# A change to a kernel

A Trainium2 kernel in raw Bass. Each change is traced through the code before it is run; then its result is given, and at the end why.

## The inputs

From the reference program:

~~~python
kernel_name = 'mk_early_fusion_d2_tok_img1024_r4_685913'
~~~

The reference program's inputs, by name, type and shape:

~~~text
x: float32 [16, 3, 96, 96]
txt: float32 [16, 128, 256]
L0_tok_cls_token: float32 [1, 1, 256]
L0_tok_cls_pos_embedding: float32 [1, 1, 256]
L0_tok_ln1_g: float32 [768]
L0_tok_ln1_b: float32 [768]
L0_tok_W: float32 [768, 256]
L0_tok_bias: float32 [256]
L0_tok_ln2_g: float32 [256]
L0_tok_ln2_b: float32 [256]
L0_attn_W_in: float32 [256, 560]
L0_attn_b_in: float32 [560]
L0_attn_A_log: float32 [16]
L0_attn_W_out: float32 [256, 256]
L0_attn_b_out: float32 [256]
L0_ffn_macro_w: float32 [256, 4]
L0_ffn_micro_w: float32 [4, 256, 2]
L0_ffn_gate_w: float32 [8, 256, 512]
L0_ffn_up_w: float32 [8, 256, 512]
L0_ffn_down_w: float32 [8, 512, 256]
L1_attn_Wq: float32 [256, 256]
L1_attn_bq: float32 [256]
L1_attn_Wk: float32 [256, 256]
L1_attn_bk: float32 [256]
L1_attn_Wv: float32 [256, 256]
L1_attn_bv: float32 [256]
L1_attn_Wf: float32 [256, 256]
L1_attn_bf: float32 [256]
L1_ffn_w1: float32 [4, 256, 1024]
L1_ffn_b1: float32 [4, 1024]
L1_ffn_w2: float32 [4, 1024, 256]
L1_ffn_b2: float32 [4, 256]
L1_ffn_wr: float32 [256, 4]
L1_ffn_br: float32 [4]
~~~

## The kernel

This version passes the check below. Parts that the changes do not touch are left out, as marked.

~~~python
from contextlib import ExitStack
import numpy as np
import concourse.bass as bass
from concourse import mybir
F32 = mybir.dt.float32
BF16 = mybir.dt.bfloat16
F16 = mybir.dt.float16
I32 = mybir.dt.int32
U32 = mybir.dt.uint32
ALU = mybir.AluOpType
ACT = mybir.ActivationFunctionType
AX = mybir.AxisListType.X
AXS = [mybir.AxisListType.X, mybir.AxisListType.XY]
P = 128
BATCH, TEXT, D = 16, 128, 256
# ... lines 16 to 26 left out
NT = BATCH + IT
# ... lines 28 to 32 left out
G0, E0, F0 = 4, 2, 512
SLOT0 = (BATCH * SEQ + G0 * (P - 1)) // P
W0N = 2 * KC * F0 + (F0 // P) * D
E1, F1, TOPK = 4, 1024, 2
# ... lines 37 to 44 left out
W1W = E1 * W1N
PAY0 = D + E0
PAY1 = D + E1
# ... lines 48 to 59 left out
XW0 = G0 * E0 * W0N
CW = 1024
# ... lines 62 to 64 left out
EARLY, SCANNED = 2, 11
BY_ACT = range(6, XW0 // CW)
HALVES = (0, 0, 2, 2, 1, 2, 2, 1, 2, 2, 1)
# ... lines 68 to 73 stand in the diff
class Region:
# ... lines 75 to 89 left out
class Chain:
    def __init__(self, eng, sem):
        self.eng, self.sem, self.n, self.loop = eng, sem, 0, None
    def link(self, ins):
        ins.then_inc(self.sem, 1)
        if self.loop is None:
            self.n += 1
            self.eng.wait_ge(self.sem, self.n)
        else:
            self.loop[1] += 1
            self.eng.wait_ge(self.sem, self.loop[0] * self.loop[2] + (self.n + self.loop[1]))
    def begin(self, i, per):
        self.loop = [i, 0, per]
    def end(self, trips):
        assert self.loop[1] == self.loop[2], self.loop
        self.n += trips * self.loop[2]
        self.loop = None
# ... lines 107 to 118 left out
def known(i, value):
    return isinstance(i, int) and i == value
# ... lines 121 to 130 left out
def build(nc, txt, patches, wtok, cols, rows_a, consts, pe_table, wsmall, w0, wattn, rows_f, w1, wsmall1,
          b2rows, out):
    with ExitStack() as ctx:
        def sb(name, shape, dt=F32):
            return ctx.enter_context(nc.sbuf_tensor(name, shape, dt))
        def sem(name):
            return ctx.enter_context(nc.semaphore(name))
        h = sb("h", [P, NT, D])
        XW, YW = G0 * E0 * W0N, 16800
        X = sb("X", [P, XW])
        Y = sb("Y", [P, YW])
        stage = sb("stage", [P, 2, CW])
# ... lines 143 to 155 left out
        ra = sb("ra", [P, 12, NT])
        rb = sb("rb", [P, 12, NT])
        rc = sb("rc", [P, 12, NT])
        oh = sb("oh", [P, TOPK, 4, NT])
# ... lines 160 to 165 left out
        gates = sb("gates", [P, TOPK, NT])
        posf = sb("posf", [P, TOPK, NT])
        pos = sb("pos", [P, TOPK, NT], I32)
        minus = rc[:, 2 * TOPK:3 * TOPK, :]
        low7 = rc[:, 0:TOPK, :].bitcast(I32)
        high7 = rc[:, TOPK:2 * TOPK, :].bitcast(I32)
        tok = stats.rearrange("p t a b -> p (t a b)")[:, 0:3 * SLOT1].rearrange("p (i s) -> p i s", i=3)
# ... lines 173 to 179 stand in the diff
        xs1 = nc.dram_tensor("xs1", [TOKENS, PAY1], F32).ap()
# ... lines 181 to 188 left out
        k_reset = cst[:, at:at + 4 * NT]; at += 4 * NT
# ... lines 190 to 194 left out
        k_row, k_patch, k_class = (cst[:, at + i:at + i + 1] for i in range(3))
        c_g1, c_b1 = ccols[:, 0:6], ccols[:, 6:12]
        c_bz, c_bq, c_bk = ccols[:, 12:14], ccols[:, 14:16], ccols[:, 16:18]
        c_bcd, c_alog, c_nega = ccols[0:96, 18:19], ccols[0:96, 19:20], ccols[0:96, 20:21]
# ... lines 199 to 207 left out
        GS = SB * SEQ
        sB, sC, sD, sA = (rs.take([GS]) for _ in range(4))
# ... lines 210 to 216 left out
        pay = Region(Y, YW, pay_at).take([NT, PAY0])
        pT = ry.take([2, PC, IPAD])
        wox = ry.take([KC, D + NR])
        gT = ry.take([2, KC, 2, P])
# ... lines 221 to 237 left out
        inrow0, intile0 = hots0.take([NT, P], BF16), hots0.take([NT, 3, SLOT0], BF16)
# ... lines 239 to 241 left out
        pay1 = ra1.take([NT, PAY1])
# ... lines 243 to 255 left out
        c_b1c = small1[:, 4 * KC:4 * KC + (F1 // P) * E1]
        c_br = small1[:, NSM1 - E1:NSM1]
        gb1 = rl.take([(F1 // P) * E1])
        gbh, gbl = rl.take([(F1 // P) * E1], F16), rl.take([(F1 // P) * E1], F16)
# ... lines 260 to 285 left out
        inrow1, intile1 = early.take([TOPK * NT, P], BF16), early.take([TOPK * NT, 3, SLOT1], BF16)
# ... lines 287 to 325 left out
        w0_split = sem("w0_split")
        w0_loaded = [sem(f"w0_loaded{i}") for i in range(XW // CW // 2)]
# ... lines 328 to 333 stand in the diff
        nega_ready = sem("nega_ready")
# ... lines 335 to 338 left out
        tok_added = sem("tok_added")
# ... lines 340 to 348 stand in the diff
        g_ready = sem("g_ready")
# ... lines 350 to 353 left out
        w_high = sem("w_high")
        stats_ready = sem("stats_ready")
        logits_ready = sem("logits_ready")
        sig_ready = sem("sig_ready")
        choice_ready = sem("choice_ready")
        count_psum = sem("count_psum")
        pay_ready = sem("pay_ready")
# ... lines 361 to 375 left out
        hot_ready = sem("hot_ready")
# ... lines 377 to 384 left out
        b2_loaded = sem("b2_loaded")
# ... lines 386 to 399 stand in the diff
        xTb_image = sem("xTb_image")
# ... lines 401 to 417 left out
        h3_added = sem("h3_added")
# ... lines 419 to 426 stand in the diff
        x1_tr = sem("x1_tr")
# ... lines 428 to 450 left out
        def store_image(engine, i):
            n = len(range(i, BATCH, PER))
            image = sum1[BATCH * P:TOKENS].rearrange("(j r) d -> j r d", r=P)[0:n, i * IMG:(i + 1) * IMG, :]
            pieces = lambda ap: ap.rearrange("b s d -> b (s d)").rearrange("b (q e) -> q b e", q=16)
            engine.dma_start(pieces(out[i:BATCH:PER, 0:IMG, :]), pieces(image)).then_inc(out_written, 16)
# ... lines 456 to 460 left out
        def pe_count(pe, done):
            pe.wait_ge(choice_ready, done + 1)
            flat = ohb.rearrange("p g t -> p (g t)")
            nc.tensor.matmul(PS[:, 7, 0:4 * NT], upper[:, :], flat, start=True, stop=True)
            nc.tensor.matmul(PS[:, 7, 128:128 + 4 * NT], onesb[:, :], flat, start=True, stop=True)\
                .then_inc(count_psum, 1)
        def row_pieces(done):
# ... lines 468 to 489 stand in the diff
        def over(ap, n):
            return ap.unsqueeze(1).broadcast_to([P, n, NT])
# ... lines 492 to 507 left out
        def sum_over(chain, out_, values):
            chain.link(nc.vector.tensor_reduce(out_, values.rearrange("p g t -> p t g"), AX, ALU.add))
# ... lines 510 to 528 left out
        def positions(dve, chain, choices, tiles, done, inrow, intile, unit):
            hot = rc[:, 0:4, :]
            odd, so, paired, moved = (sm[:, 12 + 4 * i:16 + 4 * i] for i in range(4))
            if choices == 2:
                chain.link(nc.vector.tensor_tensor(hot, oh[:, 0], oh[:, 1], ALU.add))
                chain.link(nc.vector.tensor_tensor(hot, hot, over(k_valid, 4), ALU.mult))
            else:
# ... lines 536 to 546 stand in the diff
            tl, st, sl = sm[:, 0:4], sm[:, 4:8], sm[:, 8:12]
            over_tokens = lambda ap: ap.unsqueeze(2).broadcast_to([P, 4, NT])
            chain.link(nc.vector.tensor_reduce(tl, full[:, :, unit - 1:NFULL:unit], AX, ALU.add))
# ... lines 550 to 553 left out
            if unit == 2:
# ... lines 555 to 557 left out
                chain.link(nc.vector.tensor_scalar(so, so, -1.0, float(TILES1 - 1), ALU.mult, ALU.add))
# ... lines 559 to 575 stand in the diff
            chain.link(nc.vector.tensor_copy(pos[:, 0:choices, :], slots_of))
            chain.link(nc.vector.tensor_scalar(row_of, pos[:, 0:choices, :], P - 1, None, ALU.bitwise_and))
            nc.vector.tensor_scalar(minus[:, 0:choices, :], row_of, -1.0, None, ALU.mult).then_inc(rows_known, 1)
            chain.link(nc.vector.tensor_scalar(first_of, pos[:, 0:choices, :], -P, None, ALU.bitwise_and))
            n = choices * NT
            each = lambda ap, m: ap.rearrange("p c t -> p (c t)").unsqueeze(2).broadcast_to([P, n, m])
            along = lambda ap, m: ap.unsqueeze(1).broadcast_to([P, n, m])
            chain.link(nc.vector.tensor_tensor(intile[:, :, 2, :], each(first_of, tiles), along(slot_at[:, 0:tiles], tiles),
# ... lines 584 to 590 stand in the diff
            sf, sg_ = tok[:, 0, 0:tiles], tok[:, 1, 0:SINGLES1]
# ... lines 592 to 605 left out
            dve.wait_ge(map_psum, done + 1)
# ... lines 607 to 611 left out
            dve.wait_ge(source_ready, done + 1)
# ... lines 613 to 616 left out
        def top_of(dve, e):
            dve.wait_ge(w0_split, 3 * e + 2)
            both = w0x[:, 6 * e * CW:(6 * e + 4) * CW].rearrange("p (c s n) -> p c s n", c=2, s=2)[:, :, 0, :]
            return nc.vector.tensor_reduce(tops[:, e:e + 1], both, AXS[1], ALU.max, apply_absolute_value=True)
        def top_of_half(e, half):
            at_ = e * W1N + half * CW
            return nc.vector.tensor_reduce(tops[:, 2 * e + half:2 * e + half + 1], w1h[:, at_:at_ + CW], AX, ALU.max,
                                           apply_absolute_value=True)
        def dve_bound(dve, chain, weights, bound):
# ... lines 626 to 634 stand in the diff
                chain.link(nc.vector.tensor_tensor(top, top, top, ALU.mult))
                chain.link(nc.vector.tensor_scalar(un, top, float(D * D) / 2 ** 15, 1e-20, ALU.mult, ALU.max))
# ... lines 637 to 647 stand in the diff
            return w_.rearrange("p (e n) -> p e n", n=words)[:, bass.ds(e, 1), :].rearrange("p e n -> p (e n)")
        def pe_experts0(pe):
# ... lines 650 to 653 left out
                ins.then_inc(x_tr, 1)
# ... lines 655 to 660 stand in the diff
                        off = in_w0(s * W0N + (u * KC + k) * F0)
                        for x_, at_ in ((xh, off), (xh, off + CW), (xl, off)):
# ... lines 663 to 666 left out
            def transpose_h(i, s):
                pe.wait_ge(h_ready, 2 * i + s + 1)
                for c in range(4):
                    ins = nc.tensor.transpose(PS[:, 4 + s, c * P:(c + 1) * P], hh[:, s, c * P:(c + 1) * P], k_ident)
# ... lines 671 to 676 stand in the diff
                    off = in_w0(s * W0N + 2 * KC * F0 + c * D)
                    for n, (h_, at_) in enumerate(((hTh, off), (hTh, off + CW), (hTl, off))):
# ... lines 679 to 685 left out
            def tile(i, slot, j):
# ... lines 687 to 692 left out
                if not known(i, 0):
                    last = held[1] if slot == 1 or isinstance(i, int) and held[0] == i - 1 else weights(i - 1)
# ... lines 695 to 710 left out
        def act_experts0(act):
# ... lines 712 to 715 left out
            def nonlinear(i, s):
                act.wait_ge(gate_psum, 2 * i + s + 1)
# ... lines 718 to 724 stand in the diff
# ... lines 725 to 746 left out
        def dve_experts0(dve, chain):
            def split_x(i, slot, j):
                dve.wait_ge(x_hi, i + 1)
                nc.vector.tensor_tensor(xl[:, slot].rearrange("p k r -> p (k r)"), PS[:, 7, 0:KC * P],
                                        xh[:, slot].rearrange("p k r -> p (k r)"), ALU.subtract).then_inc(x_lo, 1)
                dve.wait_ge(x_in[slot], 16 * (j + 1))
                nc.vector.tensor_copy(wall[:, bass.ds(i, 1), :], xin[:, slot:slot + 1, D:PAY0]).then_inc(x_w, 1)
# ... lines 754 to 761 left out
            def split_h(i, s):
                dve.wait_ge(hT_hi, 2 * i + s + 1)
                nc.vector.scalar_tensor_tensor(out=hTl[:, s, :, :].rearrange("p c r -> p (c r)"), in0=PS[:, 4 + s, 0:F0],
                                               scalar=hscale[:, 0:1], in1=hTh[:, s, :, :].rearrange("p c r -> p (c r)"),
                                               op0=ALU.mult, op1=ALU.subtract).then_inc(hT_lo, 1)
# ... lines 767 to 784 left out
        def pool_slots(pool, tiles, lag, gather, send):
            for n in range(tiles + lag):
                if n < tiles:
# ... lines 788 to 794 stand in the diff
                if n >= 2:
                    pool.wait_ge(x_tr, n - 1)
                    pool.wait_ge(x_w, n - 1)
# ... lines 798 to 803 stand in the diff
                    pool.wait_ge(dest_ready, 1)
                pool.wait_ge(y_copied, i + 1)
                nc.gpsimd.indirect_dma_start(
                    out=sum0, out_offset=bass.IndirectOffsetOnAxis(ap=dest[:, i:i + 1], axis=0),
                    in_=ybuf[:, i % 2, :], in_offset=None, compute_op=ALU.add).then_inc(y_out[i % 2], 16)
            pool_slots(pool, SLOT0, 3, gather, send)
        def pe_experts1(pe, meanwhile):
# ... lines 811 to 848 left out
            def tile(i, slot, j):
# ... lines 850 to 854 left out
                if not known(i, 0):
                    last = held[1] if slot == 1 or isinstance(i, int) and held[0] == i - 1 else weights(i - 1)
# ... lines 857 to 877 left out
        def act_experts1(act):
# ... lines 879 to 894 left out
            def copy_y(i, slot, j):
                for a in range(tiles_of(i)):
# ... lines 897 to 899 left out
                    nc.scalar.activation(y1buf[:, slot, a, :], PS[:, 4 + a, 0:D], ACT.Copy,
                                         scale=wall1[:, bass.ds(first_tile(i) + a, 1)]).then_inc(y1_copied, 1)
# ... lines 902 to 914 left out
        def dve_experts1(dve, chain):
# ... lines 916 to 946 left out
            def tile(i, slot, j):
# ... lines 948 to 952 left out
                if known(i, 0):
                    dve.wait_ge(c_copied, 2)
                    nc.vector.tensor_tensor(rest1[:, :, :], csum.unsqueeze(1).broadcast_to([P, E1, D]), rest1[:, :, :],
                                            ALU.subtract).then_inc(rest_ready, 1)
# ... lines 957 to 989 left out
        def sp_rest(sp):
# ... lines 991 to 994 left out
            sp.wait_ge(pay_ready, 1)
# ... lines 996 to 1007 left out
            sp.dma_start(wvx[:, :, PAY1:PAYV], wsmall1[:, 0:KC * E1].rearrange("p (k e) -> p k e", k=KC)).then_inc(attn_loaded, 16)
            sp.dma_start(rowsF.rearrange("p a n -> p (a n)"), rows_f.broadcast_to([P, 2 * D])).then_inc(attn_loaded, 16)
# ... lines 1010 to 1019 left out
        def act_rest(act, roots, normal):
            roots()
            act.wait_ge(scales_ready, 6)
            def norm_row(t):
                normal(pay[:, t, 0:D], h[:, t, :], t, P).then_inc(pay_normed, 1)
            for t in range(2):
                norm_row(t)
            act.wait_ge(logits_ready, 1)
# ... lines 1028 to 1049 stand in the diff
            raw, tmp = rc[:, :, :], rb[:, :, :]
# ... lines 1051 to 1054 left out
            def off_mean():
                chain.link(nc.vector.tensor_tensor(tmp, over_tiles(mv[:, :, 0]), over_routes(sums[:, 0:NR]), ALU.mult))
                chain.link(nc.vector.tensor_tensor(raw, raw, tmp, ALU.subtract))
# ... lines 1058 to 1083 stand in the diff
            chain.link(ins)
# ... lines 1085 to 1088 left out
        def sp_attention(sp):
            sp.wait_ge(h_loaded[2], 16 * len(BACK[2]))
            sp.dma_start(b2all.rearrange("p a n -> p (a n)"), b2rows.broadcast_to([P, E1 * D])).then_inc(b2_loaded, 16)
            with sp.Fori(0, W1W // CW // 2) as n:
                for k in range(2):
                    sp.wait_ge(stage_free, 2 * n + (k + 1))
                    sp.dma_start(stage[:, k, :], w1[:, bass.ds((2 * n + k) * CW, CW)]).then_inc(stage_full[k], 16)
# ... lines 1096 to 1098 left out
        def bias_out(pe, e, parts=range(F1 // P)):
# ... lines 1100 to 1107 left out
            if e % 2 and n == 3 * (F1 // P):
                ins.then_inc(c_psum, 1)
# ... lines 1110 to 1113 left out
        def pe_attention(pe):
# ... lines 1115 to 1135 left out
            def project(b, slot):
                pe.wait_ge(xTb_copied, b + 1)
                pe.wait_ge(xTb_image, b + 1)
                for bank, w_, done in ((0, wq, q_psum), (1, wk, k_psum)):
# ... lines 1140 to 1143 left out
                    ins.then_inc(done, 1)
# ... lines 1145 to 1173 left out
            def values(b, slot):
# ... lines 1175 to 1181 left out
                nc.tensor.matmul(PS[:, 6, 0:PAY1], pT1[:, slot, :], vb[:, slot, :], start=False, stop=True).then_inc(pr_psum, 1)
# ... lines 1183 to 1230 left out
            def batch(b, slot):
# ... lines 1232 to 1235 left out
                    values(b - 1, 1 - slot)
# ... lines 1237 to 1243 stand in the diff
                if b < BATCH - 1:
# ... lines 1245 to 1247 left out
            heads(pe, batch)
# ... lines 1249 to 1255 stand in the diff
                                     ACT.Copy).then_inc(xTi_copied, 1)
# ... lines 1257 to 1265 left out
            def exps(b):
                act.wait_ge(s_max, b + 1)
                nc.scalar.activation(nmax, smax, ACT.Copy, scale=-SCALE).then_inc(max_negated, 1)
# ... lines 1269 to 1282 left out
            def copy_v(b, slot):
                act.wait_ge(v_psum, b + 1)
                nc.scalar.activation(vb[:, slot, :], PS[:, 2, 0:PAY1], ACT.Copy)
                nc.scalar.activation(base1[:, :, b:b + 1], PS[:, 2, PAY1:PAYV].unsqueeze(2), ACT.Copy).then_inc(v_copied, 1)
            def copy_vi(n):
# ... lines 1288 to 1290 left out
                nc.scalar.activation(base1[0:r, :, t:t + 1], PS[0:r, 5, PAY1:PAYV].unsqueeze(2), ACT.Copy).then_inc(vi_copied, 1)
            def chunk(n, k, j):
                act.wait_ge(stage_full[k], 16 * (j + 1))
                nc.scalar.activation(w1h[:, bass.ds(n * CW, CW)], stage[:, k, :], ACT.Copy).then_inc(w_high, 1)
# ... lines 1295 to 1300 left out
            nc.scalar.activation(sums1[:, 0:E1], PS[:, 5, 8 + KC * E1:8 + (KC + 1) * E1], ACT.Copy).then_inc(prep_copied, 1)
# ... lines 1302 to 1304 left out
            nc.scalar.activation(sums1[:, E1:2 * E1], PS[:, 2, D:PAY1], ACT.Copy).then_inc(prep_copied, 1)
# ... lines 1306 to 1334 left out
        def pool_attention(pool):
# ... lines 1336 to 1347 left out
            def bias(b):
                pool.wait_ge(xn_ready, NF + b + 1)
                nc.gpsimd.tensor_tensor(h[:, b, :], h[:, b, :], rowsF[:, 1, :], ALU.add).then_inc(bf_added, 1)
            def low(n):
                k = n % 2
                pool.wait_ge(w_high, len(BY_ACT) + n + 1)
                nc.gpsimd.tensor_tensor(w1l[:, n * CW:(n + 1) * CW], stage[:, k, :], w1h[:, n * CW:(n + 1) * CW],
                                        ALU.subtract).then_inc(stage_free, 1)
# ... lines 1356 to 1374 left out
        def dve_attention(dve, chain, scales):
# ... lines 1376 to 1384 left out
            def norm_image(n):
                t = BATCH + n
                nc.vector.tensor_scalar(xnF[:, 2 + n, :], h[:, t, :], mv[:, t, 0:1], rstd[:, t:t + 1],
                                        ALU.subtract, ALU.mult).then_inc(xi_ready, 1)
            def rope_of(b, i):
                bank, bias, done = ((0, c_bq, q_psum), (1, c_bk, k_psum))[i]
                dve.wait_ge(done, b + 1)
# ... lines 1392 to 1401 left out
            def maxima(b):
# ... lines 1403 to 1405 left out
                nc.vector.tensor_reduce(smax[0:IMG, 1:2], sB1[0:IMG, :], AX, ALU.max).then_inc(s_max, 1)
# ... lines 1407 to 1411 left out
            def add_text(b, slot):
# ... lines 1413 to 1415 left out
                whole = rsum[:, slot, 0:1]
                nc.vector.tensor_scalar(part1[:, :, bass.ds(b, 1)], PS[:, 6, D:PAY1].unsqueeze(2), whole, None, ALU.mult)
                nc.vector.scalar_tensor_tensor(out=hb, in0=PS[:, 6, 0:D].unsqueeze(1), scalar=whole, in1=hb,
                                               op0=ALU.mult, op1=ALU.add).then_inc(h3_added, 1)
# ... lines 1420 to 1428 stand in the diff
            dve.wait_ge(y_done, SLOT0)
# ... lines 1430 to 1445 left out
            def batch(b, slot):
# ... lines 1447 to 1466 left out
                if b in TOPS_IN:
                    e, half = divmod(TOPS_IN.index(b), 2)
                    dve.wait_ge(w_high, len(BY_ACT) + W1N // CW * e + half + 1)
# ... lines 1470 to 1507 left out
        def sp_layer1(sp):
# ... lines 1509 to 1512 left out
            sp.wait_ge(pay_ready, 2)
# ... lines 1514 to 1518 left out
        def act_layer1(act, roots, normal):
            roots()
            act.wait_ge(scales_ready, 10)
            def norm_row(t):
                normal(pay1[:, t, 0:D], h[:, t, :], t, P).then_inc(pay_normed, 1)
# ... lines 1524 to 1534 stand in the diff
                .then_inc(c_copied, 1)
            act_experts1(act)
            summed(act)
            for i in range(1, PER):
# ... lines 1539 to 1546 stand in the diff
                        ins = nc.tensor.matmul(PS[:, 6, 0:D], left, w_[:, off:off + D], start=(first and c == 0 and n == 0),
                                               stop=(last and c == F1 // P - 1 and n == 2))
                return ins
# ... lines 1550 to 1555 left out
            pe.wait_ge(stage_free, AHEAD + W1W // CW)
# ... lines 1557 to 1563 left out
            biases_sum(2, False, False)
            pe.wait_ge(slots_ready, 2)
# ... lines 1566 to 1575 stand in the diff
            for t in (BATCH - 1, NT - 1):
# ... lines 1577 to 1586 left out
            v1, v2 = ra[:, 8, :], ra[:, 9, :]
            first_max(chain, lg, v1, oh[:, 0], rc[:, 0:4, :], rc[:, 4:8, :])
# ... lines 1589 to 1611 stand in the diff
        def _(sp):
# ... lines 1613 to 1620 left out
            sp.dma_start(rows.rearrange("p a n -> p (a n)"), rows_a.broadcast_to([P, 6 * D])).then_inc(rows_loaded, 16)
# ... lines 1622 to 1626 left out
            for m in range(XW // CW // 2):
# ... lines 1628 to 1631 left out
                sp.dma_start(to, w0[:, at:at + 2 * CW]).then_inc(w0_loaded[m], 16)
# ... lines 1633 to 1635 left out
        def _(pool):
# ... lines 1637 to 1647 left out
            pool.sem_inc(stage_free, 2)
# ... lines 1649 to 1653 left out
            nc.gpsimd.tensor_scalar(spare[:, :], spare[:, :], k_row, None, ALU.add).then_inc(consts_ready, 1)
# ... lines 1655 to 1666 left out
            def split(n, pieces):
                if n in BY_ACT:
                    pool.wait_ge(w_high, n - BY_ACT[0] + 1)
                else:
                    pool.wait_ge(w0_loaded[n // 2], 16)
                    if n >= 2:
                        pool.wait_ge(w0_split, n - 1)
                    nc.gpsimd.tensor_copy(w0_high(n), w0_landing(n)).then_inc(own_high, 1)
                    pool.wait_ge(own_high, n + 1)
                w = CW // pieces
                for c in range(pieces):
                    of = slice(c * w, (c + 1) * w)
                    ins = nc.gpsimd.tensor_tensor(w0_low(n)[:, of], w0_landing(n)[:, of], w0_high(n)[:, of], ALU.subtract)
                ins.then_inc(w0_split, 1)
# ... lines 1681 to 1689 stand in the diff
            asked = [0]
# ... lines 1691 to 1698 left out
            nc.scalar.mul(c_nega, c_nega, -1.0).then_inc(nega_ready, 1)
# ... lines 1700 to 1778 left out
            for g in range(SG):
                act.wait_ge(bcd_psum, 6 + g + 1)
                nc.scalar.activation(sD[32 * g:32 * g + 32, :].rearrange("p (b s) -> p b s", s=SEQ)[:, :, 0:IMG],
                                     PS[64:96, BCD_IMAGE[g], 0:SB * IMG].rearrange("p (b s) -> p b s", s=IMG),
                                     ACT.Identity, bias=c_bcd[64:96, :]).then_inc(d_moved, 1)
# ... lines 1784 to 1792 stand in the diff
                nc.scalar.activation(w0_high(n), w0_landing(n), ACT.Copy).then_inc(w_high, 1)
            chunk = BY_ACT[0]
# ... lines 1795 to 1971 left out
        def _(dve):
# ... lines 1973 to 2077 left out
            def add_bout(t, n):
                rows_ = h[:, t:t + n, :]
                nc.vector.tensor_tensor(rows_, rows_, r_bout.unsqueeze(1).broadcast_to([P, n, D]), ALU.add)\
                    .then_inc(bout_added, 1)
# ... lines 2082 to 2090 stand in the diff
                .then_inc(base_ready, 1)
# ... lines 2092 to 2095 left out
            for rows_, t0, t1 in ((P, 0, BATCH), (IROWS, BATCH, NT)):
# ... lines 2097 to 2103 stand in the diff
            for lo, hi, at_, cc in ((0, IMG, 0, by_batch(cI, IMG)), (IMG, SEQ, SB * IMG, by_batch(sC, SEQ)[:, :, IMG:SEQ])):
                nc.vector.tensor_tensor(sA[0:96, at_:at_ + SB * (hi - lo)].rearrange("p (b s) -> p b s", b=SB),
                                        by_batch(sS, SEQ)[:, :, lo:hi], cc, ALU.mult).then_inc(sc_ready, 1)
            bias = PS[:, 6, (NT + KC + 1) * NR:(NT + KC + 2) * NR]
# ... lines 2108 to 2117 left out
            for i in range(NT // 2):
                dve.wait_ge(o_psum, i + 1)
                for a in range(2):
# ... lines 2121 to 2125 left out
                    nc.vector.scalar_tensor_tensor(out=rc[0:rows_, :, t], in0=from_[:, D:D + NR], scalar=yv[0:rows_, t:t + 1],
                                                   in1=rc[0:rows_, :, t], op0=ALU.mult, op1=ALU.add).then_inc(h_added, 1)
# ... lines 2128 to 2243 left out
~~~

## The check

Each version is built for the chip and then run in the instruction-level simulator with its race detector on. The run must end, and the outputs must be finite and agree with the reference within bounds. A version can fail by a data race, a semaphore race, a deadlock, NaN or inf, wrong values, a read of memory that it has not written, or a refusal by the build. The simulator fills memory that was never written with NaN and refuses most reads of bytes that still belong to an earlier tile.

## Change 1, to the kernel above

~~~diff
--- before.py
+++ after.py
@@ -68,6 +68,8 @@
 TOPS_AT = (2, 4, 6, 8)
 NR = G0 + G0 * E0
 AHEAD = 2
+GATES0 = 6
+LATE_LOW = XW0 // CW - 2
 SAT = 17.0
 def ceil_even(n):
     return n + n % 2
@@ -173,7 +175,6 @@
         slote = sb("slote", [P, SLOT1], I32)
         spare = sb("spare", [P, SLOT1])
         slot_at = sb("slot_at", [P, SLOT1])
-        nearly = stage[:, 0, :].bitcast(BF16).rearrange("p (c n) -> p c n", n=P)
         PS = ctx.enter_context(nc.psum_tensor("PS", [P, 8, 512], F32))
         xs0 = nc.dram_tensor("xs0", [TOKENS, PAY0], F32).ap()
         sum0 = nc.dram_tensor("sum0", [TOKENS + SLOT0 * P, D], F32).ap()
@@ -328,6 +329,8 @@
         consts_ready = sem("consts_ready")
         rows_known = sem("rows_known")
         dve_done = sem("dve_done")
+        pool_done = sem("pool_done")
+        whole_ready = sem("whole_ready")
         act_done = sem("act_done")
         var_ready = sem("var_ready")
         std_ready = sem("std_ready")
@@ -340,9 +343,7 @@
         xn_ready = sem("xn_ready")
         xn_tr = sem("xn_tr")
         bcd_psum = sem("bcd_psum")
-        sp_ready = sem("sp_ready")
-        delta_ready = sem("delta_ready")
-        decay_ready = sem("decay_ready")
+        scan_step = sem("scan_step")
         sc_ready = sem("sc_ready")
         y_psum = sem("y_psum")
         z_psum = sem("z_psum")
@@ -386,14 +387,12 @@
         h_loaded = [sem(f"h_loaded{i}") for i in range(len(BACK))]
         out_written = sem("out_written")
         slots_ready = sem("slots_ready")
-        amax_ready = sem("amax_ready")
+        scale_step = sem("scale_step")
         act_hot = sem("act_hot")
         prep_copied = sem("prep_copied")
         prep_psum = sem("prep_psum")
         base_ready = sem("base_ready")
         pay_normed = sem("pay_normed")
-        amax_psum = sem("amax_psum")
-        scale_ready = sem("scale_ready")
         attn_loaded = sem("attn_loaded")
         xTi_copied = sem("xTi_copied")
         xTb_copied = sem("xTb_copied")
@@ -419,8 +418,7 @@
         small1_loaded = sem("small1_loaded")
         rest_ready = sem("rest_ready")
         c_copied = sem("c_copied")
-        gb_ready = sem("gb_ready")
-        gb_split = sem("gb_split")
+        gb_step = sem("gb_step")
         c_psum = sem("c_psum")
         biased = sem("biased")
         x1_in = [sem("x1_in0"), sem("x1_in1")]
@@ -468,22 +466,24 @@
             first, last = ACT_ROWS[done], (1 + done) * NT
             step = -(-(last - first) // PIECES[done])
             return [(c, min(c + step, last)) for c in range(first, last, step)]
-        def act_rows(act, done, inrow):
+        def act_rows(act, done, inrow, room):
             act.wait_ge(rows_known, done + 1)
             n = ACT_ROWS[done]
+            nearly = (room if done else room.rearrange("p a k t n -> p (a k t n)"))[:, 0:n * P // 2].bitcast(BF16)\
+                .rearrange("p (c n) -> p c n", n=P)
             column = minus.rearrange("p c t -> p (c t)")
             for c in range(n):
                 nc.scalar.activation(nearly[:, c, :], k_iota, ACT.Abs, bias=column[:, c:c + 1]).then_inc(act_hot, 1)
             act.wait_ge(act_hot, sum(ACT_ROWS[0:done + 1]) + done)
-            nc.scalar.activation(inrow[:, 0:n, :], nearly[:, 0:n, :], ACT.Relu, bias=1.0, scale=-1.0).then_inc(act_hot, 1)
+            nc.scalar.activation(inrow[:, 0:n, :], nearly, ACT.Relu, bias=1.0, scale=-1.0).then_inc(act_hot, 1)
         def pe_slots(pe, done, n, tiles, inrow, intile):
             pieces = [c for c, _ in row_pieces(done)]
-            earlier = done * len(row_pieces(0))
+            earlier = done * (1 + len(row_pieces(0)))
             pe.wait_ge(act_hot, sum(ACT_ROWS[0:done + 1]) + done + 1)
             pe.wait_ge(hot_ready, earlier + 1)
             for i in range(n):
                 if i in pieces:
-                    pe.wait_ge(hot_ready, earlier + pieces.index(i) + 1)
+                    pe.wait_ge(hot_ready, earlier + pieces.index(i) + 2)
                 ins = nc.tensor.matmul(PS[:, 7, 0:3 * tiles], inrow[:, i, :], intile[:, i, :, :].rearrange("p a b -> p (a b)"),
                                        start=(i == 0), stop=(i == n - 1))
             ins.then_inc(map_psum, 1)
@@ -536,11 +536,10 @@
                 chain.link(nc.vector.tensor_tensor(hot, oh[:, 0], over(k_valid, 4), ALU.mult))
             nc.vector.tensor_copy(ohb[:, :, :], hot).then_inc(choice_ready, 1)
             dve.wait_ge(count_psum, done + 1)
-            before_, total, upto = rc[:, 0:4, :], rc[:, 4:8, :], rc[:, 8:12, :]
+            before_, upto = rc[:, 0:4, :], rc[:, 8:12, :]
+            ahead, total = PS[:, 7, 0:4 * NT], PS[:, 7, 128:128 + 4 * NT]
             flat = lambda ap: ap.rearrange("p g t -> p (g t)")
-            nc.vector.tensor_copy(flat(before_), PS[:, 7, 0:4 * NT])
-            chain.link(nc.vector.tensor_copy(flat(total), PS[:, 7, 128:128 + 4 * NT]))
-            chain.link(nc.vector.tensor_tensor_scan(flat(upto), k_reset, flat(total), 0.0, ALU.mult, ALU.add))
+            chain.link(nc.vector.tensor_tensor_scan(flat(upto), k_reset, total, 0.0, ALU.mult, ALU.add))
             n_of = upto[:, :, NT - 1:NT].broadcast_to([P, 4, NFULL])
             full = raf[:, 0:4 * NFULL].rearrange("p (g k) -> p g k", g=4)
             chain.link(nc.vector.tensor_tensor(full, n_of, k_fill[:, :, :], ALU.is_gt))
@@ -559,17 +558,21 @@
                 chain.link(nc.vector.tensor_tensor(moved, sl, paired, ALU.add))
                 chain.link(nc.vector.scalar_tensor_tensor(out=moved, in0=so, scalar=float(P), in1=moved, op0=ALU.mult,
                                                           op1=ALU.subtract))
-            chain.link(nc.vector.tensor_tensor(upto, upto, total, ALU.subtract))
-            chain.link(nc.vector.tensor_tensor(before_, before_, upto, ALU.add))
+            chain.link(nc.vector.tensor_tensor(flat(upto), flat(upto), total, ALU.subtract))
+            chain.link(nc.vector.tensor_tensor(flat(before_), ahead, flat(upto), ALU.add))
+            if done == 0:
+                dve.wait_ge(whole_ready, 1)
+                nc.vector.reciprocal(rb[:, 6, :], rb[:, 4, :]).then_inc(whole_ready, 1)
             if unit == 2:
                 chain.link(nc.vector.tensor_tensor(upto, before_, over_tokens(paired), ALU.is_ge))
                 chain.link(nc.vector.tensor_tensor(upto, upto, over_tokens(moved), ALU.mult))
             chain.link(nc.vector.tensor_tensor(before_, before_, over_tokens(sl), ALU.add))
             if unit == 2:
                 chain.link(nc.vector.tensor_tensor(before_, before_, upto, ALU.add))
-            for c in range(choices):
-                chain.link(nc.vector.tensor_tensor(total, oh[:, c], before_, ALU.mult))
-                sum_over(chain, posf[:, c, :], total)
+            chosen = rc[:, 4:4 + 4 * choices, :].rearrange("p (c g) t -> p c g t", g=4)
+            chain.link(nc.vector.tensor_tensor(chosen, oh[:, 0:choices], before_.unsqueeze(1).broadcast_to([P, choices, 4, NT]),
+                                               ALU.mult))
+            chain.link(nc.vector.tensor_reduce(posf[:, 0:choices, :], chosen.rearrange("p c g t -> p c t g"), AX, ALU.add))
             slots_of = posf[:, 0:choices, :]
             chain.link(nc.vector.tensor_tensor(slots_of, slots_of, k_far.unsqueeze(1).broadcast_to([P, choices, NT]), ALU.add))
             row_of, first_of = low7[:, 0:choices, :], high7[:, 0:choices, :]
@@ -584,7 +587,7 @@
                                                ALU.is_equal))
             nc.vector.tensor_tensor(intile[:, :, 0, :], intile[:, :, 2, :],
                                     k_tile[:, 0:n].unsqueeze(2).broadcast_to([P, n, tiles]), ALU.mult)
-            nc.vector.tensor_scalar(intile[:, :, 1, :], intile[:, :, 2, :], k_row, None, ALU.mult)
+            nc.vector.tensor_scalar(intile[:, :, 1, :], intile[:, :, 2, :], k_row, None, ALU.mult).then_inc(hot_ready, 1)
             for c0, c1 in row_pieces(done):
                 nc.vector.tensor_tensor(inrow[:, c0:c1, :], each(row_of, P)[:, c0:c1],
                                         along(k_iota, P)[:, c0:c1], ALU.is_equal).then_inc(hot_ready, 1)
@@ -626,9 +629,9 @@
             chain.link(nc.vector.tensor_reduce(amax[:, 0:1], weights, AX, ALU.max,
                                                apply_absolute_value=True))
             bound(amax[:, 0:1])
-            dve.sem_inc(amax_ready, 1)
+            dve.sem_inc(scale_step, 1)
         def dve_scale(dve, chain, layer):
-            dve.wait_ge(amax_psum, layer + 1)
+            dve.wait_ge(scale_step, 3 * layer + 2)
             top, scale_, un = amax[:, 2:3], hscale[:, 2 * layer:2 * layer + 1], hscale[:, 2 * layer + 1:2 * layer + 2]
             chain.link(nc.vector.tensor_reduce(top, PS[:, 5 - layer, 0:P], AX, ALU.max))
             if layer == 0:
@@ -637,11 +640,11 @@
             else:
                 chain.link(nc.vector.tensor_scalar(un, top, 1.0 / 2 ** 15, 1e-20, ALU.mult, ALU.max))
             chain.link(nc.vector.reciprocal(scale_, un))
-            dve.sem_inc(scale_ready, 1)
+            dve.sem_inc(scale_step, 1)
         def pe_scale(pe, layer):
-            pe.wait_ge(amax_ready, layer + 1)
+            pe.wait_ge(scale_step, 3 * layer + 1)
             nc.tensor.matmul(PS[:, 5 - layer, 0:P], amax[:, 0:1].broadcast_to([P, P]), k_ident, start=True, stop=True)\
-                .then_inc(amax_psum, 1)
+                .then_inc(scale_step, 1)
         def slot_expert(pe, i, experts):
             return pe.value_load(slote[0:1, bass.ds(i, 1)], min_val=0, max_val=experts - 1)
         def expert_weights(w_, words, e):
@@ -655,6 +658,8 @@
             def products_in(i, s, w_, slot):
                 if s == 0:
                     pe.wait_ge(x_lo, i + 1)
+                if known(i, 0):
+                    pe.wait_ge(w0_split, LATE_LOW + s)
                 for u in range(2):
                     n = 0
                     for k in range(KC):
@@ -671,6 +676,8 @@
                 ins.then_inc(hT_psum, 1)
             def product_out(i, s, w_):
                 pe.wait_ge(hT_lo, 2 * i + s + 1)
+                if known(i, 0) and s == 1:
+                    pe.wait_ge(w0_split, XW // CW)
                 if s == 0:
                     wait_from(pe, y_copied, i)
                 for c in range(4):
@@ -718,7 +725,7 @@
                 nc.scalar.activation(sg[:, s, :], PS[:, s, 0:F0], ACT.Silu).then_inc(act_out, 1)
             def split_h(i, s):
                 if known(i, 0) and s == 0:
-                    act.wait_ge(scale_ready, 1)
+                    act.wait_ge(scale_step, 3)
                 act.wait_ge(hT_psum, 2 * i + s + 1)
                 nc.scalar.activation(hTh[:, s, :, :].rearrange("p c r -> p (c r)"), PS[:, 4 + s, 0:F0], ACT.Copy,
                                      scale=hscale[:, 0:1]).then_inc(hT_hi, 1)
@@ -788,7 +795,7 @@
                     gather(n)
                 if n >= lag:
                     send(n - lag)
-        def pool_slots0(pool):
+        def pool_slots0(pool, split):
             pool.wait_ge(rows_stored, 48)
             pool.wait_ge(source_ready, 1)
             def gather(n):
@@ -798,6 +805,8 @@
                 nc.gpsimd.indirect_dma_start(
                     out=xin[:, n % 2, :], out_offset=None, in_=xs0,
                     in_offset=bass.IndirectOffsetOnAxis(ap=source[:, n:n + 1], axis=0)).then_inc(x_in[n % 2], 16)
+                if n in (1, 2):
+                    split(LATE_LOW + n - 1, 1)
             def send(i):
                 if i == 0:
                     pool.wait_ge(sum_based, 32)
@@ -1028,22 +1037,51 @@
             nc.scalar.activation(rb[:, :, :], ra[:, :, :], ACT.Sigmoid).then_inc(sig_ready, 1)
             for t in range(2, NT):
                 norm_row(t)
-            act.wait_ge(w0_split, XW // CW)
-            act_rows(act, 0, inrow0)
+            act_rows(act, 0, inrow0, gT)
             act_experts0(act)
             act_attention(act, roots, normal)
             act_layer1(act, roots, normal)
         def pe_rest(pe):
             pe_count(pe, 0)
             pe_slots(pe, 0, NT, SLOT0, inrow0, intile0)
-            pe.wait_ge(w0_split, XW // CW)
             pe.wait_ge(slots_ready, 1)
             pe.wait_ge(dest_ready, 1)
             pe_experts0(pe)
             pe_attention(pe)
             pe_layer1(pe)
-        def pool_rest(pool):
-            pool_slots0(pool)
+        def pool_gates0(pool):
+            chain = Chain(pool, pool_done)
+            micro = rb[:, 4:12, :].rearrange("p (g e) t -> p e g t", e=E0)
+            chosen = ra[:, 4:12, :].rearrange("p (e g) t -> p e g t", g=4)
+            macro, u, score, whole = rb[:, 0:4, :], rb[:, 10:12, :], rb[:, 0, :], rb[:, 4, :]
+            pool.wait_ge(sig_ready, 1)
+            pool.wait_ge(choice_ready, 1)
+            nc.gpsimd.tensor_tensor(macro, macro, oh[:, 0], ALU.mult)
+            chain.link(nc.gpsimd.tensor_tensor(chosen, micro, oh[:, 0].unsqueeze(1).broadcast_to([P, E0, 4, NT]), ALU.mult))
+            nc.gpsimd.tensor_tensor(macro[:, 0:2], macro[:, 0:2], macro[:, 2:4], ALU.add)
+            chain.link(nc.gpsimd.tensor_tensor(chosen[:, :, 0:2], chosen[:, :, 0:2], chosen[:, :, 2:4], ALU.add))
+            nc.gpsimd.tensor_tensor(score, macro[:, 0], macro[:, 1], ALU.add)
+            chain.link(nc.gpsimd.tensor_tensor(u, chosen[:, :, 0], chosen[:, :, 1], ALU.add))
+            nc.gpsimd.tensor_scalar(rb[:, 5, :], score, 1e-9, None, ALU.add)
+            chain.link(nc.gpsimd.tensor_tensor(whole, u[:, 0], u[:, 1], ALU.add))
+            chain.link(nc.gpsimd.tensor_scalar(whole, whole, 1e-9, None, ALU.add))
+            nc.gpsimd.tensor_tensor(whole, whole, rb[:, 5, :], ALU.mult).then_inc(whole_ready, 1)
+            pool.wait_ge(whole_ready, 2)
+            chain.link(nc.gpsimd.tensor_tensor(whole, score, rb[:, 6, :], ALU.mult))
+            nc.gpsimd.tensor_tensor(pay[:, :, D:PAY0].rearrange("p t e -> p e t"), u, whole.unsqueeze(1).broadcast_to([P, E0, NT]),
+                                    ALU.mult).then_inc(pay_ready, 1)
+        def pool_gates1(pool):
+            pool.wait_ge(sig_ready, 2)
+            pool.wait_ge(choice_ready, 2)
+            for c in range(TOPK):
+                ins = nc.gpsimd.tensor_tensor(rb[:, 4 + 4 * c:8 + 4 * c, :], oh[:, c], over(gates[:, c, :], 4), ALU.mult)
+            ins.then_inc(pool_done, 1)
+            pool.wait_ge(pool_done, GATES0 + 1)
+            nc.gpsimd.tensor_tensor(pay1[:, :, D:PAY1].rearrange("p t g -> p g t"), rb[:, 4:8, :], rb[:, 8:12, :], ALU.add)\
+                .then_inc(pay_ready, 1)
+        def pool_rest(pool, split):
+            pool_gates0(pool)
+            pool_slots0(pool, split)
             pool_attention(pool)
             pool_layer1(pool)
         def dve_rest(dve, chain, scales, inverse_roots):
@@ -1058,26 +1096,9 @@
             scales(0, NT, off_mean)
             nc.vector.tensor_tensor(ra[:, :, :], raw, over_tiles(rstd[:, :]), ALU.mult).then_inc(logits_ready, 1)
             dve.wait_ge(logits_ready, 1)
-            top, score, a, b = rc[:, 8, :], rc[:, 9, :], rc[:, 10, :], rc[:, 11, :]
+            top = rc[:, 8, :]
             chain.link(nc.vector.tensor_scalar(rc[:, 0:4, :], ra[:, 0:4, :], SAT, None, ALU.min))
             first_max(chain, rc[:, 0:4, :], top, oh[:, 0], oh[:, 1], rc[:, 4:8, :])
-            dve.wait_ge(sig_ready, 1)
-            chain.link(nc.vector.tensor_reduce(score, rb[:, 0:4, :].rearrange("p g t -> p t g"), AX, ALU.max))
-            chain.link(nc.vector.tensor_scalar(a, score, 1e-9, None, ALU.add))
-            chain.link(nc.vector.reciprocal(a, a))
-            chain.link(nc.vector.tensor_tensor(score, score, a, ALU.mult))
-            u = ra[:, 0:2, :]
-            micro = rb[:, 4:12, :].rearrange("p (g e) t -> p e g t", e=E0)
-            for e in range(E0):
-                chain.link(nc.vector.tensor_tensor(rc[:, 0:4, :], micro[:, e], oh[:, 0], ALU.mult))
-                sum_over(chain, u[:, e, :], rc[:, 0:4, :])
-            chain.link(nc.vector.tensor_tensor(a, u[:, 0, :], u[:, 1, :], ALU.add))
-            chain.link(nc.vector.tensor_scalar(a, a, 1e-9, None, ALU.add))
-            chain.link(nc.vector.reciprocal(a, a))
-            chain.link(nc.vector.tensor_tensor(a, a, score, ALU.mult))
-            for e in range(E0):
-                chain.link(nc.vector.tensor_tensor(pay[:, :, D + e], u[:, e, :], a, ALU.mult))
-            dve.sem_inc(pay_ready, 1)
             positions(dve, chain, 1, SLOT0, 0, inrow0, intile0, 1)
             for e in range(len(TOPS_AT), G0 * E0 - 2):
                 ins = top_of(dve, e)
@@ -1237,7 +1258,7 @@
                 if b < BATCH - 2:
                     text(b + 2, slot)
                 if b == BATCH - 1:
-                    pe.wait_ge(gb_split, 1)
+                    pe.wait_ge(gb_step, 2)
                     pe.wait_ge(stage_free, AHEAD + 2 * W1N // CW)
                     bias_out(pe, 0, range(0, F1 // P // 2))
                 transpose_p(b)
@@ -1249,7 +1270,7 @@
             values(BATCH - 1, (BATCH - 1) % 2)
         def act_attention(act, roots, normal):
             act.wait_ge(small1_loaded, 16)
-            nc.scalar.activation(gb1, c_b1c, ACT.Gelu).then_inc(gb_ready, 1)
+            nc.scalar.activation(gb1, c_b1c, ACT.Gelu).then_inc(gb_step, 1)
             def image(n):
                 act.wait_ge(xi_tr, n + 1)
                 nc.scalar.activation(xTi[:, :, n, :], PS[:, IMAGE_BANK[n], 0:KC * P].rearrange("p (k r) -> p k r", k=KC),
@@ -1420,9 +1441,9 @@
                 dve.wait_ge(h3_added, ADDED_TEXT[b])
                 nc.vector.bn_stats(stats[:, bass.ds(b, 1), 0, :], hb).then_inc(stats_ready, 1)
             chain.link(nc.vector.memset(rc[:, 0:8, :], 0.0))
-            dve.wait_ge(gb_ready, 1)
+            dve.wait_ge(gb_step, 1)
             chain.link(nc.vector.tensor_copy(gbh, gb1))
-            nc.vector.tensor_tensor(gbl, gb1, gbh, ALU.subtract).then_inc(gb_split, 1)
+            nc.vector.tensor_tensor(gbl, gb1, gbh, ALU.subtract).then_inc(gb_step, 1)
             dve.wait_ge(attn_loaded, 96)
             chain.link(nc.vector.memset(k_mask[:, 0:IMG], 0.0))
             chain.link(nc.vector.tensor_copy(k_mask[:, IMG:SEQ], k_causal))
@@ -1524,11 +1545,12 @@
             for t in range(6):
                 norm_row(t)
             act.wait_ge(logits_ready, 3)
-            nc.scalar.activation(rb[:, 0, :], rb[:, 1, :], ACT.Exp).then_inc(sig_ready, 1)
+            nc.scalar.activation(gates[:, 0, :], rb[:, 1, :], ACT.Sigmoid, scale=-1.0)
+            nc.scalar.activation(gates[:, 1, :], rb[:, 1, :], ACT.Sigmoid).then_inc(sig_ready, 1)
             for t in range(6, NT):
                 norm_row(t)
             act.wait_ge(stage_free, AHEAD + W1W // CW)
-            act_rows(act, 1, inrow1)
+            act_rows(act, 1, inrow1, stage[:, 0, :])
             act.wait_ge(c_psum, 2)
             nc.scalar.activation(rest1[:, 0:2, :].rearrange("p e n -> p (e n)"), PS[:, C_BANKS[0], :], ACT.Copy)
             nc.scalar.activation(rest1[:, 2:4, :].rearrange("p e n -> p (e n)"), PS[:, C_BANKS[1], :], ACT.Copy)\
@@ -1539,8 +1561,8 @@
                 store_image(nc.scalar, i)
         def pe_layer1(pe):
             pe.wait_ge(small1_loaded, 16)
-            def biases_sum(e, first, last):
-                for c in range(F1 // P):
+            def biases_sum(e, first, last, parts=range(F1 // P)):
+                for c in parts:
                     off = e * W1N + KC * F1 + c * D
                     for n, (g_, w_) in enumerate(((gbh, w1h), (gbh, w1l), (gbl, w1h))):
                         left = g_[:, e * (F1 // P) + c:e * (F1 // P) + c + 1].broadcast_to([P, P])
@@ -1566,10 +1588,12 @@
             pe.wait_ge(dest_ready, 2)
             pe_scale(pe, 1)
             pe.wait_ge(c_copied, 1)
+            biases_sum(3, False, False, range(0, F1 // P // 2))
             def meanwhile():
-                biases_sum(3, False, True).then_inc(c_psum, 1)
+                biases_sum(3, False, True, range(F1 // P // 2, F1 // P)).then_inc(c_psum, 1)
             pe_experts1(pe, meanwhile)
         def pool_layer1(pool):
+            pool_gates1(pool)
             pool_slots1(pool)
         def dve_layer1(dve, chain, scales):
             dve.wait_ge(stats_ready, 2 * NT)
@@ -1589,23 +1613,13 @@
             chain.link(nc.vector.scalar_tensor_tensor(out=l2, in0=oh[:, 0], scalar=-1e30, in1=lg, op0=ALU.mult, op1=ALU.add))
             first_max(chain, l2, v2, oh[:, 1], rc[:, 0:4, :], rc[:, 4:8, :])
             nc.vector.tensor_tensor(rb[:, 1, :], v2, v1, ALU.subtract).then_inc(logits_ready, 1)
-            dve.wait_ge(w_high, len(BY_ACT) + W1W // CW)
-            top_of_half(E1 - 1, 1)
-            dve.wait_ge(sig_ready, 2)
-            ga, gb_ = gates[:, 0, :], gates[:, 1, :]
-            chain.link(nc.vector.tensor_scalar(ra[:, 10, :], rb[:, 0, :], 1.0, None, ALU.add))
-            chain.link(nc.vector.reciprocal(ga, ra[:, 10, :]))
-            chain.link(nc.vector.tensor_tensor(gb_, ga, rb[:, 0, :], ALU.mult))
-            chain.link(nc.vector.tensor_tensor(rb[:, 4:8, :], oh[:, 0], over(ga, 4), ALU.mult))
-            chain.link(nc.vector.tensor_tensor(rb[:, 8:12, :], oh[:, 1], over(gb_, 4), ALU.mult))
-            chain.link(nc.vector.tensor_tensor(rb[:, 4:8, :], rb[:, 4:8, :], rb[:, 8:12, :], ALU.add))
-            chain.link(nc.vector.tensor_copy(pay1[:, :, D:PAY1], rb[:, 4:8, :].rearrange("p g t -> p t g")))
-            dve.sem_inc(pay_ready, 1)
             positions(dve, chain, TOPK, SLOT1, 1, inrow1, intile1, 2)
             def add_bias(a_):
                 chain.link(nc.vector.tensor_reduce(amax[:, 3:4], c_b1c, AX, ALU.max, apply_absolute_value=True))
                 chain.link(nc.vector.scalar_tensor_tensor(out=a_, in0=a_, scalar=float(D), in1=amax[:, 3:4],
                                                           op0=ALU.mult, op1=ALU.add))
+            dve.wait_ge(w_high, len(BY_ACT) + W1W // CW)
+            chain.link(top_of_half(E1 - 1, 1))
             dve_bound(dve, chain, tops[:, 0:2 * E1], add_bias)
             dve_experts1(dve, chain)
         @block.sync
@@ -1681,9 +1695,9 @@
             for n in range(EARLY):
                 split(n, 4)
             pool.wait_ge(xni_ready, IT)
-            for n in range(EARLY, XW // CW):
+            for n in range(EARLY, LATE_LOW):
                 split(n, 4 if n < SCANNED else 1)
-            pool_rest(pool)
+            pool_rest(pool, split)
         @block.scalar
         def _(act):
             chain = Chain(act, act_done)
@@ -1784,9 +1798,9 @@
             act.wait_ge(d_moved, 9)
             chain.link(nc.scalar.activation(sA[0:96, :], sD[0:96, :], ACT.Abs))
             chain.link(nc.scalar.activation(sA[0:96, :], sA[0:96, :], ACT.Exp, scale=-1.0))
-            nc.scalar.activation(sA[0:96, :], sA[0:96, :], ACT.Ln, bias=1.0).then_inc(sp_ready, 1)
-            act.wait_ge(delta_ready, 1)
-            nc.scalar.activation(sA[0:96, :], sD[0:96, :], ACT.Exp, scale=c_nega).then_inc(decay_ready, 1)
+            nc.scalar.activation(sA[0:96, :], sA[0:96, :], ACT.Ln, bias=1.0).then_inc(scan_step, 1)
+            act.wait_ge(scan_step, 2)
+            nc.scalar.activation(sA[0:96, :], sD[0:96, :], ACT.Exp, scale=c_nega).then_inc(scan_step, 1)
             def high_half(n):
                 act.wait_ge(w0_loaded[n // 2], 16)
                 act.wait_ge(w0_split, n - 1)
@@ -2082,9 +2096,9 @@
             dve.wait_ge(xnt_ready, BATCH)
             add_bout(0, 8)
             add_bout(8, 8)
-            dve.wait_ge(sp_ready, 1)
+            dve.wait_ge(scan_step, 1)
             nc.vector.scalar_tensor_tensor(out=sD[0:96, :], in0=sD[0:96, :], scalar=0.0, in1=sA[0:96, :],
-                                           op0=ALU.max, op1=ALU.add).then_inc(delta_ready, 1)
+                                           op0=ALU.max, op1=ALU.add).then_inc(scan_step, 1)
             dve.wait_ge(prep_psum, 2)
             dve.wait_ge(petab_ready, PETAB + 2)
             nc.vector.tensor_copy(wox[:, :, D:D + NR], PS[:, 6, NT * NR:(NT + KC) * NR].rearrange("p (k r) -> p k r", k=KC))\
@@ -2097,7 +2111,7 @@
                 ins = nc.vector.tensor_tensor(raw[0:rows_, :, t0:t1], in_bank[0:rows_, :, t0:t1],
                                               over_tiles(std_)[0:rows_, :, t0:t1], ALU.mult)
             chain.link(ins)
-            dve.wait_ge(decay_ready, 1)
+            dve.wait_ge(scan_step, 3)
             chain.link(nc.vector.memset(sA[0:96, :].rearrange("p (b s) -> p b s", s=SEQ)[:, :, 0:1], 0.0))
             chain.link(nc.vector.tensor_tensor_scan(sS[0:96, :], sA[0:96, :], sB[0:96, :], 0.0, ALU.mult, ALU.add))
             by_batch = lambda ap, n: ap[0:96, :].rearrange("p (b s) -> p b s", s=n)
~~~

### Trace

1. Inventory, in diff order.
- Constants GATES0 = 6 and LATE_LOW = XW0//CW − 2; `nearly` over `stage` removed.
- Semaphores: pool_done and whole_ready added. scan_step replaces three, scale_step three, gb_step two.
- act_rows takes `room` (gT for layer 0, stage[:, 0, :] for layer 1). pe_slots counts one more hot_ready per layer.
- positions reads counts from PSUM bank 7 directly, adds a reciprocal handshake and merges the choice loop into `chosen`.
- dve_bound, dve_scale, pe_scale and ACT split_h use scale_step.
- PE tile 0 waits on w0_split; pool_slots0 runs the last two splits; the full w0_split waits of ACT and PE go.
- pool_gates0 and pool_gates1 take the gate arithmetic from DVE; pay_ready moves to Pool.
- Layer 1: two Sigmoids write `gates`, the bias sum of expert 3 is halved, and top_of_half moves after positions.

2. Does merging create a wait that a wrong increment can meet? scan_step: ACT Ln makes 1, DVE waits 1 and makes 2, ACT waits 2 and makes 3, DVE waits 3; each increment follows the previous wait. scale_step: DVE 1, PE waits 1 and makes 2, DVE waits 2 and makes 3, ACT waits 3. Layer 1 asks for `3 * layer + 1` = 4, then 5, and ends at 6. DVE passed its own 3 before layer 1, so 4 cannot come early. gb_step: ACT 1, DVE 2, PE waits 2. Serial chains throughout.

3. hot_ready: the first increment is now on the intile row product, and `earlier = done * (1 + len(row_pieces(0)))`. With p pieces, layer 0 gives 1 for intile and 2..p+1 for pieces; PE waits 1, then `pieces.index(i) + 2`. Layer 1 starts at p+1 and asks p+2 first. The unincremented tile product precedes it on the strict FIFO Vector queue. Consistent.

4. act_rows room. gT is `[2, KC, 2, P]`: W0N and x indexing with KC = 256/128 = 2 give 1024 words, the same as stage[:, 0, :], so n up to 16 fits as before. Earlier users of gT: the output projection reads it, and DVE waits o_psum before h_added; the rows_known increment comes later on DVE, so ACT writes after those reads. Later reuse by Pool: it waits `source_ready`, which follows map_psum, which follows PE's act_hot wait, which includes the Relu read. Does gT share bytes with pay or with hots0 (inrow0, intile0)? The offsets pay_at and the hots0 region are left out; this stays open.

5. PSUM counts. `tensor_tensor_scan(flat(upto), k_reset, total...)` has one PSUM input, as do `upto - total` and `ahead + upto`. The Trainium skill's PSUM page allows at most one PSUM tensor input to VectorE, so these are legal. When is bank 7 overwritten? pe_slots writes it after act_hot and hot_ready, both after the last `ahead` read. before_ is now first written by the linked add; rc[:, 0:4] held `hot`, whose reader, the ohb copy, is past count_psum.

6. `chosen = rc[:, 4:4 + 4 * choices]`. With choices = 2 it covers rows 4..11, over upto (8..11). upto was last read by `before_ + upto`, linked before. The reduce over "p c t g" gives [P, choices, NT]. low7 (rows 0..1), high7 (2..3) and minus (4..5) are written only after links behind their old readers. Patterns have three free dimensions at most. Clean.

7. pool_gates0 by hand. Waits sig_ready 1 (rb) and choice_ready 1 (oh). Links: chosen product 1, halves 2, u 3, sum 4, epsilon 5; the product makes whole_ready 1; DVE reciprocal makes 2; link 6 for whole = score·rb[6]. GATES0 = 6 matches, and pool_gates1 waits 7. Row reuse: rb[5], rb[4], rb[10:12] are written after link 1 finished the micro reads. rb[4] is rewritten only after whole_ready 2, so after DVE read it. Unlinked partners (macro, score, rb[5]) precede a linked instruction and stay on the same partitions, so the Trainium skill's GPSIMD warning about different cores does not apply. All operands are SBUF.

8. Value: u·score/((sum+eps)(score+eps)) equals the old product. score is now the sigmoid of the chosen group rather than the maximum; ties occur only above SAT = 17, where sigmoids differ by about 1e-8. No underflow: 1e-18 fits fp32.

9. Does Pool's ra[:, 4:12] meet DVE's `full` in raf[:, 0:4·NFULL]? If raf is flat ra, safety needs NFULL ≤ NT. Both definitions are left out.

10. Deadlock over whole_ready: DVE waits in positions; Pool needs splits 0..21, ACT's Sigmoid and choice_ready, all earlier on their queues. ACT high_half(23) waits w0_split ≥ 22 = LATE_LOW, met by the splits before pool_rest. Met exactly.

11. Late splits. XW0/CW = 8·3072/1024 = 24, LATE_LOW = 22. gather(1) then split 22 (count 23); gather(2) waits x_tr 1 and x_w 1, then split 23 (count 24). Group 3 is the worst: s = 0 uses chunks 18..20 and waits 22; s = 1 uses 21, 22 for products_in and waits 23; its product_out uses chunk 23 and waits 24. x_tr 1 precedes products_in on PE, and x_w 1 comes from DVE split_x(0). No cycle. Tile 1's inputs need at most chunk 22, already waited on; later outputs follow tile 0's wait.

12. Could DVE's top_of(7), waiting 3·7+2 = 23, block? It now needs gather(1), which needs source_ready. The visible loop runs e = 4, 5 after positions; the site of e = 6, 7 is left out. If placed after positions, 23 is met without DVE. Stage reuse: SP loads w1 only after h_loaded[2], behind the sends, which follow both splits.

13. Layer 1. 1/(1+e^d) = Sigmoid(−d) and e^d/(1+e^d) = Sigmoid(d); sig_ready 2 sits on the second one. Pool reads gates after it and oh after choice_ready 2, forms the products in rb[4:12] with pool_done 7, and pay_ready reaches 2.

14. Bias halves: `first` is False, so no `start` clears bank 6; stop falls at c = 7, inside the second half. The low weights are covered by PE's stage_free wait. The sum was already open across into `meanwhile`, with biases_sum(2) unfinished, so the first half adds to the same group.

15. Weighing: every printed chain closes. Open are gT's overlap (wrong values or a race), raf's extent (a race) and the site of the last top_of calls (deadlock); none is shown to fail. The riskiest new access is PE reading late low halves, closed by `pe.wait_ge(w0_split, LATE_LOW + s)` and the wait for XW // CW. The forecast is a pass.

Verdict before the run: it passes the check (chance of passing: 77 in 100).

### Result

The version failed with a data race.

~~~text
RaceCondition: Single-core race (core 0)
WRITE(ra) without proper synchronization with prior op READ(ra) which is Activation instruction #146, but this WRITE is only synchronized with Activation instructions through #143.
Prior Instruction I-1413 : ACT Activation wait:S[logits_ready]>=1 out=[dt.float32@rb_set:[[264, 128], [1, 264]]] in=[dt.float32@ra_set:[[264, 128], [1, 264]], 0, 1, 0] func=ActivationFunctionType.Sigmoid  update:S[sig_ready]++1
Current Instruction I-8917 : DVE TensorTensor wait:S[dve_done]>=97 out=[dt.float32@ra_set:[[264, 128], [1, 84]]] in=[dt.float32@rc_set+197:[[264, 128], [22, 4], [0, 21]], dt.float32@cst_set+366:[[693, 128], [1, 84]]] op=AluOpType.is_gt  update:S[dve_done]++1
~~~

## Trying a fix

The message pairs ACT's Sigmoid, I-1413, which reads all 264 words of ra, with DVE's `ALU.is_gt`, I-8917, which writes ra's first 84 words: `full`, 4 by 21. DVE is ordered behind Activation instruction #143; the read is #146. DVE starts the Sigmoid through logits_ready, but nothing then makes DVE wait for it. Moving the gates to Pool deleted `dve.wait_ge(sig_ready, 1)` from dve_rest. The whole_ready handshake, which implies sig_ready through Pool, comes after `full`. Step 9 compared `full` only with Pool; those rows start at word 88 and miss it. The repair tried here puts sig_ready before `full`. The spot just before it leaves the count handshake free. Using `done + 1` also restores layer 1's deleted wait, likewise in front of positions' writes.

~~~diff
--- before.py
+++ after.py
@@ -543,4 +543,5 @@
             n_of = upto[:, :, NT - 1:NT].broadcast_to([P, 4, NFULL])
             full = raf[:, 0:4 * NFULL].rearrange("p (g k) -> p g k", g=4)
+            dve.wait_ge(sig_ready, done + 1)
             chain.link(nc.vector.tensor_tensor(full, n_of, k_fill[:, :, :], ALU.is_gt))
             tl, st, sl = sm[:, 0:4], sm[:, 4:8], sm[:, 8:12]
~~~

sig_ready 1 rises when the Sigmoid completes, so DVE can no longer overwrite ra under it. ACT needs only logits_ready and earlier work there, and in layer 1 logits_ready 3, all made before positions; no cycle arises. The second increment follows the first on ACT, so neither count is ambiguous. The remaining risk is a hidden second fault: gT's overlap, the removed w0_split waits, or the left-out top_of site. Chance of passing: 77 in 100.

The patched version passed the check.

The run confirms the cause and the layer 0 repair; the patched version was not run on a chip. The wait cures the fault and keeps the gates on Pool. At layer 1 it adds order that this fault does not need: the printed Sigmoids there read `rb` and write `gates`, and `full`, still in `ra`, overlaps neither. "in front of positions' writes" is too wide: the writes of `hot`, `ohb` and `upto` precede the wait. The try's "no cycle arises" rests in part on the bodies of `roots` and `normal`, which are left out; the patched run ended, so no deadlock showed in it.

## Why change 1 failed

A semaphore wait orders its engine after everything the signalling instruction did, its reads included. Before the change, DVE's wait on `sig_ready` stood ahead of a read of `rb`, and by that same wait protected ACT's read of `ra`.

The Trainium skill's architecture overview calls unsynchronised engine access to the same memory a real hazard: on a chip a late Sigmoid could read 0/1 flags in place of logits (not run).

The trace in hindsight. Step 9 stopped short. It asked whether Pool's `ra[:, 4:12]` meets `full`, and never asked who else touches `ra`. Its own question has a harmless answer, since Pool's rows stay clear of `full`.

Step 7 recorded "Waits sig_ready 1 (rb)" for Pool, and step 1 noted that the gate arithmetic leaves DVE. No step listed the waits that left DVE with that block; at layer 0 `sig_ready` was treated as protecting only `rb`. Step 9 already supposed `raf` to be flat `ra`. With that, the deleted wait, the printed Sigmoid and the `full` write were enough to show the race. Step 10 came near, following `whole_ready` back to the Sigmoid, but did not note that the `full` write precedes DVE's wait on it.

The "raf's extent" race that step 15 left open was against Pool, the wrong partner. Step 15's "every printed chain closes" was false: the order from the Sigmoid's read of `ra` to the `full` write was open, and the forecast of a pass fell with it. The other two doubts of step 15, gT's overlap and the site of the last top_of calls, brought no failure in the patched version's run.

To carry over. When a block with a semaphore wait moves to another engine, list every buffer that the signalling instruction, and the work ordered before it, reads as well as writes, and check each later access, by the old engine or by work ordered behind it, that relied on that wait.
